# A change to a kernel

A Trainium2 kernel in Tile. Each change is traced through the code before it is run; then its result is given, and at the end why.

## The inputs

From the reference program:

~~~python
kernel_name = 'mk_recurrent_d1_jaxref_r4_487fc5'
def setup_inputs(seed: int=0):
    np.random.seed(seed)
    _w = jnp.asarray
    def _L0_attn_setup():
        import jax, jax.numpy as jnp
        import numpy as np
        HIDDEN = 512
        KEY = 512
        EPS = 1e-05
        key = jax.random.key(seed)
        k1, k2, k3 = jax.random.split(key, 3)
        B, S = (4, 512)
        x = jax.random.normal(k1, (B, S, HIDDEN), dtype=jnp.float32)
        bq = 1.0 / np.sqrt(HIDDEN)
        qkv = jax.random.uniform(k2, (HIDDEN, KEY * 3), minval=-bq, maxval=bq, dtype=jnp.float32)
        bo = 1.0 / np.sqrt(KEY)
        o_proj = jax.random.uniform(k3, (KEY, HIDDEN), minval=-bo, maxval=bo, dtype=jnp.float32)
        gamma = jnp.ones((HIDDEN,), dtype=jnp.float32)
        beta = jnp.zeros((HIDDEN,), dtype=jnp.float32)
        return {'x': x, 'qkv': qkv, 'o_proj': o_proj, 'gamma': gamma, 'beta': beta}
    _L0_attn_in = _L0_attn_setup()
    def _L0_ffn_setup():
        import jax, jax.numpy as jnp
        import numpy as np
        E, TOP_K, D, H = (8, 2, 512, 352)
        B, S = (2, 512)
        key = jax.random.key(seed)
        ks = jax.random.split(key, 8)
        x = jax.random.normal(ks[0], (B, S, D), dtype=jnp.float32)
        gate_w = jax.random.normal(ks[1], (E, D), dtype=jnp.float32) * (1.0 / np.sqrt(D))
        gate_b = jax.random.normal(ks[2], (E,), dtype=jnp.float32) * 0.01
        bias = jnp.zeros((E,), dtype=jnp.float32)
        w1 = jax.random.normal(ks[3], (E, H, D), dtype=jnp.float32) * (1.0 / np.sqrt(D))
        b1 = jax.random.normal(ks[4], (E, H), dtype=jnp.float32) * 0.01
        w2 = jax.random.normal(ks[5], (E, D, H), dtype=jnp.float32) * (1.0 / np.sqrt(H))
        b2 = jax.random.normal(ks[6], (E, D), dtype=jnp.float32) * 0.01
        return {'x': x, 'gate_w': gate_w, 'gate_b': gate_b, 'bias': bias, 'w1': w1, 'b1': b1, 'w2': w2, 'b2': b2}
    _L0_ffn_in = _L0_ffn_setup()
    _d = {'L0_attn_x': _L0_attn_in['x'], 'L0_attn_qkv': _L0_attn_in['qkv'], 'L0_attn_o_proj': _L0_attn_in['o_proj'], 'L0_attn_gamma': _L0_attn_in['gamma'], 'L0_attn_beta': _L0_attn_in['beta'], 'L0_ffn_gate_w': _L0_ffn_in['gate_w'], 'L0_ffn_gate_b': _L0_ffn_in['gate_b'], 'L0_ffn_bias': _L0_ffn_in['bias'], 'L0_ffn_w1': _L0_ffn_in['w1'], 'L0_ffn_b1': _L0_ffn_in['b1'], 'L0_ffn_w2': _L0_ffn_in['w2'], 'L0_ffn_b2': _L0_ffn_in['b2']}
    _x0 = _d['L0_attn_x']
    _d['L0_attn_x'] = jax.random.normal(jax.random.fold_in(jax.random.key(seed), 1), (2, 2048, 512), dtype=_x0.dtype)
    del _x0
    return _d
~~~

## The kernel

This version passes the check below. Parts that the changes do not touch are left out, as marked.

~~~python
import math
from contextlib import ExitStack
import concourse.bass as bass
import concourse.tile as tile
from concourse import mybir
from concourse.bass import ts
from concourse.masks import make_identity
from concourse._compat import with_exitstack
F32 = mybir.dt.float32
BF16 = mybir.dt.bfloat16
I32 = mybir.dt.int32
U16 = mybir.dt.uint16
# ... lines 13 to 16 left out
DRAM = bass.MemoryType.DRAM
P = 128
# ... lines 19 to 21 left out
def gated_attention_moe(
    ctx: ExitStack,
    tc: tile.TileContext,
    x: bass.AP,
    qkv_t: bass.AP,
    o_proj: bass.AP,
    gamma: bass.AP,
    beta: bass.AP,
    gate_wt: bass.AP,
    gate_b: bass.AP,
    gate_bias: bass.AP,
    w1_t: bass.AP,
    b1_t: bass.AP,
    w2_t: bass.AP,
    b2: bass.AP,
    out: bass.AP,
):
    nc = tc.nc
    B, S, D = x.shape
    E, _, H = w1_t.shape
    KEY = o_proj.shape[0]
    NT = B * S // P
    BT = 4
    TB = BT * P
    NB = NT // BT
    NBB = S // TB
    ND = D // P
    NK = KEY // P
    HCH = [(h, min(P, H - h)) for h in range(0, H, P)]
    NH = len(HCH)
    HL = HCH[-1][1]
    HALF = P // 2
    PAIRS = (2 * NT * P - E * 3 * HALF) // (2 * P)
    FULL = (2 * NT * P - E * HALF) // P
    NS = -(-((2 * NT * P + E * (HALF - 1)) // HALF) // 2)
    NSP = NS + NS % 2
    NM = NS - 2
    NJ = FULL + 2 * (NS - FULL)
    assert HL < P and HL % 32 == 0 and D == 512 and TB == 512
    AHEAD_OF_PAIRS = 7
    order = list(range(2 * PAIRS, 2 * PAIRS + AHEAD_OF_PAIRS)) + list(range(2 * PAIRS))
    order += list(range(len(order), NS))
    paired = range(AHEAD_OF_PAIRS, AHEAD_OF_PAIRS + 2 * PAIRS)
    assert paired.stop <= FULL
    xb = x.rearrange("b (n p) d -> p (b n) d", p=P)
    ob = out.rearrange("b (n p) d -> p (b n) d", p=P)
    dram = ctx.enter_context(tc.tile_pool(name="dram", bufs=1, space=DRAM))
    Q = P // 4
# ... lines 70 to 76 stand in the diff
    v_d = [dram.tile([P, BT, D], F32, name=f"v_d{b}") for b in range(NB)]
    zu_rows = zu_d.rearrange("(n p) d -> p n d", p=P)
    def to_planes(queue, dst, src):
        queue.dma_start(
            out=dst.rearrange("n j p e -> p (n j) e"),
            in_=src.rearrange("p n (j e) -> p (n j) e", j=4),
        )
    def from_planes(queue, dst, src):
        queue.dma_start(out=dst, in_=src.rearrange("n j (b i) e -> (j b) n (i e)", i=4))
    def turn_blocks(dst, src, rows="b i"):
        nc.vector.transpose(
            dst.rearrange(f"p c ({rows}) -> p i c b", i=4),
            src.rearrange("p (i c a) -> p i c a", i=4, a=Q),
        )
    y_rows = y_d.rearrange("(n p) d -> p n d", p=P)
    const = ctx.enter_context(tc.tile_pool(name="const", bufs=1))
    ident = const.tile([P, P], F32, name="ident")
    make_identity(nc, ident)
    gam = const.tile([P, ND], F32, name="gam")
    bet = const.tile([P, ND], F32, name="bet")
    posi = [const.tile([P, NT], I32, name=f"posi{k}") for k in range(2)]
    share = [const.tile([P, 1, NT], F32, name=f"share{k}") for k in range(2)]
    toki = const.tile([P, NSP], I32, name="toki")
    eidi = const.tile([P, NJ], I32, name="eidi")
    used = const.tile([P, 1], I32, name="used")
    b1sel = const.tile([P, NH, NJ], F32, name="b1sel")
    xscale = const.tile([P, NT], F32, name="xscale")
    xshift = const.tile([P, NT], F32, name="xshift")
    def rstd_of(pool, v, n, tag):
        def small(t):
            return pool.tile([P, BT, n], F32, name=f"{t}_{tag}", tag=f"{t}_{tag}")
        sd = small("sd")
        nc.scalar.activation(sd, v, AF.Sqrt)
        r = small("r")
        nc.vector.reciprocal(r, sd)
        c = small("c")
        nc.vector.tensor_tensor(c, r, r, ALU.mult)
        nc.vector.tensor_tensor(c, c, v, ALU.mult)
        nc.vector.tensor_scalar(c, c, -0.5, 1.5, ALU.mult, ALU.add)
        rr = small("rr")
        nc.vector.tensor_tensor(rr, r, c, ALU.mult)
        return rr
    wp = ctx.enter_context(ExitStack())
    stage_a = ExitStack()
    right = lambda st, **k: st.enter_context(tc.tile_pool(side="right", **k))
    psum = lambda st, **k: st.enter_context(tc.tile_pool(space=PSUM, **k))
    kp = right(stage_a, name="kp", bufs=BT)
    mp = right(stage_a, name="mp", bufs=1)
    stg = right(stage_a, name="stg", bufs=4)
    ps_p = psum(stage_a, name="ps_p", bufs=1)
    banks = [ps_p.tile([P, TB], F32, name=f"bank_{k}", tag=f"bank_{k}") for k in "abcd"]
    wqk = mp.tile([P, ND, D], F32, name="wqk")
    wvo = mp.tile([P, ND, D], F32, name="wvo")
    norm_a = ExitStack()
    xp = right(norm_a, name="xp", bufs=2)
    zp = right(norm_a, name="zp", bufs=BT)
    ztp = right(norm_a, name="ztp", bufs=1)
    zup = right(norm_a, name="zup", bufs=1)
    sm = right(norm_a, name="sm", bufs=2)
    ps_t = psum(norm_a, name="ps_t", bufs=2)
    ps_g = psum(norm_a, name="ps_g", bufs=1)
    z_all = zp.tile([P, BT, D], F32, name="z_all", bufs=1)
    z_own = zp.tile([P, BT, D], F32, name="z_own", bufs=1)
    xin = {}
    def load(b):
        xt = xp.tile([P, BT, D], F32, name=f"x_{b}", tag="x")
        for t in range(BT):
            queue = nc.scalar if b == 0 and t % 2 else nc.sync
            queue.dma_start(out=xt[:, t, :], in_=xb[:, b * BT + t, :])
        xin[b] = xt
    GW = P // ND
    gw = mp.tile([P, ND, GW], F32, name="gw")
    nc.vector.memset(gw, 0.0)
    b1s = const.tile([P, NH, E], F32, name="b1s")
    nc.vector.memset(b1s, 0.0)
    gb = mp.tile([P, E, 1], F32, name="gb")
    gbias = mp.tile([P, E, 1], F32, name="gbias")
    def fill_rows():
        for k in range(NM, NS):
            nc.sync.dma_start(out=y_rows[:, k, :], in_=xin[0][:, k - NM, :])
    def load_small():
# ... lines 158 to 169 stand in the diff
    w2p = wp.enter_context(tc.tile_pool(name="w2p", bufs=1, reuse_waits="tile"))
    raw = w1p.tile([P, E * ND * H], F32, name="raw", tag="w1")
    arena = w2p.tile([P, E * NH * D], F32, name="arena", tag="w2")
    w1 = []
    def load_w1(e):
        if e == 0:
            w1.append(w1p.tile([P, E, ND, H], F32, name="w1", tag="w1"))
        nc.sync.dma_start(
            out=w1[0][:, e, :, :], in_=w1_t[e].rearrange("(c p) h -> p c h", p=P)
        )
    srcs = [qkv_t[i * KEY : (i + 1) * KEY, :] for i in range(3)] + [o_proj]
    parts = [raw[:, ts(i, NK * D)].rearrange("p (c d) -> p c d", c=NK) for i in range(4)]
    def load_raw(c, pair):
        for i, queue in zip(pair, (nc.sync, nc.scalar)):
            cuts = (0, P, D) if c == 0 and i == 0 else (0, D)
            for at in (slice(*cut) for cut in zip(cuts, cuts[1:])):
                queue.dma_start(out=parts[i][:, c, at], in_=srcs[i][ts(c, P), at])
    def fold(dst, lhs, rhs, scale):
        pws = banks
        for c in range(NK):
            for r in range(ND):
                nc.tensor.matmul(
                    pws[r], lhsT=lhs[:, c, ts(r, P)], rhs=rhs[:, c, :],
                    start=(c == 0), stop=(c == NK - 1),
                )
        for r in range(ND):
            nc.scalar.mul(dst[:, r, :], pws[r], scale)
    def quarters(w):
        return [w[:, 2 * j : 2 * j + 2, ts(i, D // 2)] for i in range(2) for j in range(2)]
    def lhs_sums(s, w, parts=range(4)):
        a11, a12, a21, a22 = quarters(w)
        of = (a21, a22, ALU.add), (s[:, 0], a11, ALU.subtract), (a11, a21, ALU.subtract), (a12, s[:, 1], ALU.subtract)
        for k in parts:
            nc.vector.tensor_tensor(s[:, k], *of[k])
    def rhs_sums(t, w, parts=range(4)):
        b11, b21, b12, b22 = quarters(w)
        of = (b12, b11), (b22, t[:, 0]), (b22, b12), (b21, t[:, 1])
        for k in parts:
            nc.vector.tensor_tensor(t[:, k], *of[k], ALU.subtract)
    def fold_by_seven(dst, lhs, rhs, s, t, meanwhile):
        a11, a12, a21, a22 = quarters(lhs)
        b11, b21, b12, b22 = quarters(rhs)
        bank_a, bank_b, bank_c, bank_d = banks
        outs = dst.rearrange("p (g r) d -> p g r d", g=2)
        def whole(bank):
            return bank.rearrange("p (r d) -> p r d", r=2)
        def multiply(bank, x, y, start=False):
            for r in range(2):
                for c in range(2):
                    nc.tensor.matmul(
                        whole(bank)[:, r, :], lhsT=x[:, c, ts(r, P)], rhs=y[:, c, :],
                        start=(start and r + c == 0), stop=(c == 1), skip_group_check=True,
                    )
        def keep(i, j, bank, fifth=None):
            out = outs[:, i, :, ts(j, D // 2)]
# ... lines 225 to 231 left out
        fifth = stg.tile([P, TB], F32, name="p5_fold", tag="stg")
# ... lines 233 to 256 left out
    def norm_stats(b):
        xt = xin[b]
        mv = sm.tile([P, BT, 2], F32, name=f"mv_{b}", tag="mv")
        for t in range(BT):
            st = sm.tile([P, 6], F32, name=f"st_{b}_{t}", tag="st")
            nc.vector.bn_stats(st, xt[:, t, :])
            nc.vector.bn_aggr(mv[:, t, :], st)
# ... lines 264 to 271 left out
    def norm_rows(b):
# ... lines 273 to 285 left out
        nc.vector.tensor_copy(xscale[:, ts(b, BT)], rs[:, :, 0])
        nc.vector.scalar_tensor_tensor(
            xshift[:, ts(b, BT)], mv[:, :, 0], -1.0, rs[:, :, 0], ALU.mult, ALU.mult
        )
        ratios[b] = ratio
        if b >= BY_TE:
            to_planes(nc.sync, z_d[ts(b, BT)], z_all)
# ... lines 293 to 298 left out
    def turn_rows(b):
        if b >= BY_TE:
            zuts[b] = zup.tile([P, BT, D], F32, name=f"zuT_{b}", tag="zuT")
            from_planes(nc.sync, zuts[b], z_d[ts(b, BT)])
    def own_rows(b):
        for t in range(BT):
            dst, src = z_own[:, t, :], z_all[:, t, :]
            if b < BY_TE:
                dst = dst.rearrange("p (j c a) -> p c j a", j=4, c=ND)
                src = src.rearrange("p (c j a) -> p c j a", j=4, c=ND)
                own = ratios[b][:, t, :].unsqueeze(2).unsqueeze(3).to_broadcast([P, ND, 4, Q])
# ... lines 310 to 312 left out
    def store_rows(b):
        nc.sync.dma_start(out=zu_rows[:, ts(b, BT), :], in_=z_own)
    def keys(b):
        zT = ztp.tile([P, ND, TB], F32, name=f"zT_{b}", tag="zT")
        kT = kp.tile([P, ND, TB], F32, name=f"kT_{b}", tag="kT")
        if b < BY_TE:
            for c in range(ND):
                pt = ps_t.tile([P, TB], F32, name=f"pz_{b}_{c}", tag="pt")
                for t in range(BT):
                    nc.tensor.transpose(pt[:, ts(t, P)], z_all[:, t, ts(c, P)], ident)
                nc.scalar.copy(zT[:, c, :], pt)
        else:
            zuT = zuts.pop(b)
            for t in range(BT):
                turn_blocks(zT[:, :, ts(t, P)], zuT[:, t, :])
        def scaled(c):
            nc.scalar.activation(
                kT[:, c, :], zT[:, c, :], AF.Identity,
                scale=gam[:, c : c + 1], bias=bet[:, c : c + 1],
# ... lines 332 to 350 left out
    def score(b):
        zT = zts.pop(b)
        pg = ps_g.tile([P, TB], F32, name=f"pg_{b}", tag="pg")
# ... lines 354 to 359 left out
    def sum_scores(b):
        part = zp.tile([P, TB], F32, name=f"part_{b}", tag="part", bufs=1)
        nc.scalar.copy(part, pgs.pop(b))
        pgs[b] = part
    def keep_scores(b):
        part, ratio = pgs.pop(b), ratios.pop(b)
        pgt = ps_g.tile([P, BT, ND, GW], F32, name=f"pgt_{b}", tag="pgt")
        for t in range(BT):
            nc.tensor.transpose(
                pgt[:, t, :, :].rearrange("p c e -> p (c e)"), part[:, ts(t, P)], ident
# ... lines 370 to 374 left out
        nc.vector.tensor_tensor(
            sc[:, :, ts(b, BT)], sums,
            ratio.rearrange("p t o -> p o t").to_broadcast([P, E, BT]), ALU.mult,
        )
    def unit(b, u):
# ... lines 380 to 382 left out
        for c in range(ND):
            if u < ND:
                nc.tensor.matmul(
                    po, lhsT=wqk[:, c, ts(r, P)], rhs=kT[:, c, :],
                    start=(c == 0), stop=(c == ND - 1),
                )
            else:
                nc.tensor.matmul(
                    po, lhsT=kT[:, c, ts(r, P)], rhs=wvo[:, c, :],
                    start=(c == 0), stop=(c == ND - 1),
                )
        o = stg.tile([P, TB], F32, name=f"j_{b}_{u}", tag="stg")
# ... lines 395 to 399 left out
    NRAW = E * H // D
    HD = D // 2
    wsums, ksums = {}, {}
    areas = [arena[:, ts(i, ND * D)] for i in range(E * NH // ND)]
# ... lines 404 to 408 left out
    def key_sums(b):
        assert all(k != b for _, _, _, k in pending)
        s = ksums[b] = four(2 + b % 3)
        b11, b12, b21, b22 = (
            kts[b][:, 2 * i : 2 * i + 2, ts(j, HD)] for i in range(2) for j in range(2)
# ... lines 414 to 421 left out
        yield from ((0, k) for k in (1, 5, 2, 6))
# ... lines 423 to 427 left out
    def one_product(i, k):
        b, of_q = items[i]
        w, s, t = wqk if of_q else wvo, wsums["q" if of_q else "v"], ksums.get(b)
        a11, a12, a21, a22 = (w[:, 2 * j : 2 * j + 2, ts(i, HD)] for i in range(2) for j in range(2))
        b11, b12, b21, b22 = (
            kts[b][:, 2 * i : 2 * i + 2, ts(j, HD)] for i in range(2) for j in range(2)
        )
        if k == 2 and i in (first_late, first_late + 2):
            late_outs.append(kp.tile([P, ND * D], F32, name=f"so_{i}", tag="kT"))
        outs = (
            raw[:, ts(i % NRAW, ND * D)] if i < first_late
# ... lines 439 to 442 left out
        def multiply(bank, x, y, start=False):
            ps = bank.rearrange("p (r d) -> p r d", r=2)
            lhs, rhs = (x, y) if of_q else (y, x)
            for r in range(2):
                for c in range(2):
                    nc.tensor.matmul(
                        ps[:, r, :], lhsT=lhs[:, c, ts(r, P)], rhs=rhs[:, c, :],
                        start=(start and r + c == 0), stop=(c == 1), skip_group_check=True,
                    )
        def place(i, j):
            g, c = (i, j) if of_q else (j, i)
            return outs[:, g, :, ts(c, HD)]
        def whole(bank):
            return bank.rearrange("p (r d) -> p r d", r=2)
        def with_fifth(out, bank):
            nc.scalar.copy(out, whole(bank))
            deferred.append((made[0], nc.vector.tensor_tensor, (out, out, whole(FIFTH[i]), ALU.add)))
# ... lines 460 to 463 left out
        elif k == 5:
            multiply(bank_d, s[:, 0], t[:, 0], start=True)
            FIFTH[i] = stg.tile([P, TB], F32, name=f"p5_{i}", tag="stg")
# ... lines 467 to 491 left out
    GROUP = 8
    def route():
        with ExitStack() as rt:
            rp = rt.enter_context(tc.tile_pool(name="rp", bufs=1))
            hot = rt.enter_context(tc.tile_pool(name="hot", bufs=2))
# ... lines 497 to 522 left out
            nc.gpsimd.iota(half_i[:, :FULL], pattern=[[2, FULL]], base=0, channel_multiplier=0)
            nc.gpsimd.iota(
                half_i[:, FULL:], pattern=[[1, NJ - FULL]], base=2 * FULL, channel_multiplier=0
# ... lines 526 to 528 left out
            lane = counting("lane", [[1, Q], [Q, 4]], dt=BF16)
# ... lines 530 to 624 left out
            for k, past in enumerate(later):
# ... lines 626 to 632 left out
            def invert():
                at, which, k, t0 = groups.pop()
                for i in range(GROUP):
                    nc.tensor.matmul(
                        inv_p, lhsT=at[:, i, :], rhs=which[:, i, :, :],
                        start=(k == 0 and t0 + i == 0), stop=(k == 1 and t0 + i == NT - 1),
                    )
            for k, oh in enumerate((oh1, oh2)):
# ... lines 641 to 651 left out
                for t0 in range(0, NT, GROUP):
                    def along(v, n):
                        return v[:, t0 : t0 + GROUP].unsqueeze(2).to_broadcast([P, GROUP, n])
                    at = hot.tile([P, GROUP, P], BF16, name=f"at_{k}_{t0}", tag="at")
                    nc.vector.tensor_tensor(
                        at, lane.unsqueeze(1).to_broadcast([P, GROUP, P]),
# ... lines 658 to 669 left out
                    groups.append((at, which, k, t0))
# ... lines 671 to 688 left out
            for k in range(3):
# ... lines 690 to 695 left out
                begun.append(n)
# ... lines 697 to 708 left out
            for c in range(NH):
                nc.vector.tensor_tensor(
                    ge, mine_e, b1s[:, c, :].unsqueeze(1).to_broadcast(GS), ALU.mult
                )
                sum_e(b1sel[:, c, :])
# ... lines 714 to 722 left out
    def put(i, f, *args):
        between.setdefault(i, []).append((f, args))
# ... lines 725 to 728 left out
    for b in range(1, NB):
        at = begin[b]
        put(at, keys, b)
        put(at + 3, both, b)
        put(at + (4 if b == NB - 1 else 7), keep_scores, b)
# ... lines 734 to 745 left out
    in_order = ctx.enter_context(tc.manual_schedule())
    warm = ps_t.tile([P, TB], F32, name="warm", tag="pt")
# ... lines 748 to 773 left out
        key_sums(0)
    def rows_and_sums():
        norm_roots(1)
        norm_rows(1)
        weight_sums(wqk, "q")
    fold_by_seven(
        wvo, parts[2], parts[3], *fold_sums,
        [lambda: scale_some(2), lambda: scale_some(1), scale_last, rows_and_sums,
         lambda: score(0), lambda: sum_scores(0)],
    )
    weight_sums(wvo, "v")
    def pieces():
        n = 0
        for i, k in chain_of_products():
            if k is None:
                unit(*units.pop(next(j for j, (b, _) in enumerate(units) if b == SEVEN)))
                yield
                continue
            made[0] = n
            add_due()
            one_product(i, k)
            scale_next()
            n += 1
            if n * 4 // 7 > (n - 1) * 4 // 7:
                units.pop(0)
                yield
        while units:
            add_due(0)
            unit(*units.pop(0))
            while unstored:
                store(*unstored.pop(0))
            yield
    def sum_keys(i):
        b = i // (2 * ND) + 1
        if i == LAST:
            key_sums(SEVEN - 1)
        elif i % (2 * ND) == 4 and b < SEVEN - 1:
            if b == 1:
                scale_all()
            key_sums(b)
    projected = pieces()
    for i in range(LAST + 1):
        next(projected)
        for f, args in between.pop(i, []):
            f(*args)
        sum_keys(i)
    scale_all()
# ... lines 821 to 832 stand in the diff
    xhp = st.enter_context(tc.tile_pool(name="xhp", bufs=1))
    xs = xsp.tile([P, 4, D], F32, name="xs")
    xring = xhp.tile([P, 4, D], F32, name="xring")
    FIRST, SENT = 8, 6
    def gather(i):
        nc.gpsimd.indirect_dma_start(
            out=xs[:, (i + 1) % 4, :], out_offset=None, in_=zu_d,
            in_offset=bass.IndirectOffsetOnAxis(ap=toki[:, order[i] : order[i] + 1], axis=0),
        )
    w2_left = [4, 5, 6, 7, 0, 1, 2, 3]
    done = LAST
    W2_FROM = 2 * ND * (SEVEN - 1) + 4
    for n in route():
        for _ in range(n):
            next(projected)
            done += 1
            for f, args in between.pop(done, []):
                f(*args)
            sum_keys(done)
            if done >= W2_FROM:
                load_w2(w2_left.pop(0))
    att = ctx.enter_context(ExitStack())
    aks, aqs, avs = {}, {}, {}
    def fetch(store, pool, src, name, tag):
        def part(b, c):
            if c == 0:
                store[b] = pool().tile([P, src[b].shape[1], src[b].shape[2]], F32, name=f"{name}_{b}", tag=tag)
            nc.sync.dma_start(out=store[b][:, c, :], in_=src[b][:, c, :])
        return part
    def fetch_q(n, c):
        b, t = divmod(seq[2 * n] // 2, BT // 2)
        if c == 0:
            aqs[seq[2 * n] // 2] = qp2.tile([P, ND, 2 * P], F32, name=f"q2_{n}", tag="qT")
        half = slice(c * ND // 2, (c + 1) * ND // 2)
        nc.sync.dma_start(
            out=aqs[seq[2 * n] // 2][:, half, :], in_=qt_d[b][:, half, ts(t, 2 * P)]
        )
    assert B == 2 and NBB == 4
    seq = [t for t in reversed(range(NBB * BT))]
    seq += [NBB * BT + t for t in (8, 9, 0, 1, 6, 7, 2, 3, 4, 5, 10, 11, 12, 13, 14, 15)]
    assert all(seq[s] // 2 == seq[s + 1] // 2 for s in range(0, NT, 2))
    fetch_k = fetch(aks, lambda: kp2, kt_d, "k2", "kT")
    fetch_v = fetch(avs, lambda: vp, v_d, "v2", "v")
    NQ = 2
    early = [(fetch_q, 0, c) for c in range(2)]
# ... lines 878 to 889 stand in the diff
        assert k + n <= 4
        return slice(k, k + n)
    def turn(i, n=1):
# ... lines 893 to 899 stand in the diff
    def join(i):
        xT = xtp.tile([P, ND, P], F32, name=f"xT_{i}", tag="xT")
        turn_blocks(xT, xring[:, (i + 1) % 4, :], "i b")
        xts[i] = xT
    def places(i):
        if i < FULL:
            return [(slice(0, P), order[i])]
        return [(slice(k * HALF, (k + 1) * HALF), 2 * i - FULL + k) for k in range(2)]
    def expert(j, engine):
        return nc.values_load(
            eidi[0:1, j : j + 1], engines=[engine], min_val=0, max_val=E - 1,
            skip_runtime_bounds_check_because="a sum of E comparisons, the first of them true, less one",
        )
    def copy_w1(i):
        if i >= FULL:
            ev = expert(places(i)[1][1], mybir.EngineType.Activation)
            nc.scalar.copy(w1c, w1[0][:, bass.ds(ev, 1), :, :].rearrange("p o c h -> p (o c) h"))
    def copy_w2(i):
        if i >= FULL:
            ev = expert(places(i)[1][1], mybir.EngineType.DVE)
            for rows, c in ((P, slice(0, NH - 1)), (HL + 1, slice(NH - 1, NH))):
                nc.vector.tensor_copy(
                    w2c[:rows, c, :],
                    w2[:rows, bass.ds(ev, 1), c, :].rearrange("p o c d -> p (o c) d"),
                )
    def up(i):
        ev = experts[i] = expert(places(i)[0][1], mybir.EngineType.PE)
        xT = xts.pop(i)
        ph = ps_a.tile([P, TB], F32, name=f"ph_{i}", tag="a")[:, :H]
        for c in range(ND):
            rhs = [w1[0][:, bass.ds(ev, 1), c, :].rearrange("p o h -> p (o h)")]
            rhs += [w1c[:, c, :] for _ in places(i)[1:]]
            for k, (at, _) in enumerate(places(i)):
                nc.tensor.matmul(
                    ph[at, :], lhsT=xT[:, c, at], rhs=rhs[k],
                    start=(c == 0), stop=(c == ND - 1),
                )
        phs[i] = ph
    H2 = H // 2
    w1s, xsums = [], {}
    def w1_sums(e, i):
        if not w1s:
            w1s.append(wsp.tile([P, E, 4, ND // 2, H2], F32, name="w1s"))
        b11, b12, b21, b22 = (
            w1[0][:, e : e + 2, 2 * i : 2 * i + 2, ts(j, H2)] for i in range(2) for j in range(2)
        )
        t = [w1s[0][:, e : e + 2, k] for k in range(4)]
        x1, x2 = ((b12, b11), (b22, t[0]), (b22, b12), (b21, t[1]))[i]
        engine = nc.gpsimd if (e, i) == (0, 2) else nc.vector
        engine.tensor_tensor(t[i], x1, x2, ALU.subtract)
    def x_sums(i):
        q = wsp.tile([P, 3, ND // 2, P], F32, name=f"xs4_{i}", tag="xs4")
        (a11, a12), (a21, a22) = ([xts[i + k][:, 2 * j : 2 * j + 2] for j in range(2)] for k in range(2))
        s1, s2, s4 = (q[:, k] for k in range(3))
        for dst, x1, x2, op_ in (
            (s1, a21, a22, ALU.add), (a21, a11, a21, ALU.subtract),
            (s2, s1, a11, ALU.subtract), (s4, a12, s2, ALU.subtract),
        ):
            nc.vector.tensor_tensor(dst, x1, x2, op_)
        xsums[i] = s1, s2, a21, s4
    def up_pair(i):
        ev = experts[i] = experts[i + 1] = expert(order[i], mybir.EngineType.PE)
        (a11, a12), (_, a22) = ([xts[i + k][:, 2 * j : 2 * j + 2] for j in range(2)] for k in range(2))
        s1, s2, s3, s4 = xsums.pop(i)
        hs = [hu[:, (i + k + 1) % NHU, :H] for k in range(2)]
        (c11, c12), (c21, c22) = ([h[:, ts(j, H2)] for j in range(2)] for h in hs)
        def b(r, j):
            return lambda c: w1[0][:, bass.ds(ev, 1), 2 * r + c, ts(j, H2)]
        def t(k):
            return lambda c: w1s[0][:, bass.ds(ev, 1), k - 1, c, :]
        def made(x, y):
            ps = ps_a.tile([P, TB], F32, name="p7", tag="a")[:, :H2]
            for c in range(ND // 2):
                nc.tensor.matmul(
                    ps, lhsT=x[:, c], rhs=y(c).rearrange("p o h -> p (o h)"),
                    start=(c == 0), stop=(c == ND // 2 - 1),
                )
            return ps
        def add(out, x, y):
            nc.vector.tensor_tensor(out, x, y, ALU.add)
        nc.scalar.copy(c11, made(a11, b(0, 0)))
        p2 = made(a12, b(1, 0))
        add(c12, made(s2, t(2)), c11)
        add(c11, p2, c11)
        add(c21, made(s3, t(3)), c12)
        p5 = made(s1, t(1))
        add(c22, p5, c21)
        add(c12, p5, c12)
        add(c12, made(s4, b(1, 1)), c12)
        add(c21, made(a22, t(4)), c21)
        for k in range(2):
            del xts[i + k]
# ... lines 992 to 1006 stand in the diff
        ht = hts.pop(i)
        ev = experts.pop(i)
        py = ps_b.tile([P, D], F32, name=f"py_{i}", tag="b")
        for c, (_, hn) in enumerate(HCH):
            k = hn + 1 if c == NH - 1 else hn
            rhs = [w2[:k, bass.ds(ev, 1), c, :].rearrange("p o d -> p (o d)")]
            rhs += [w2c[:k, c, :] for _ in places(i)[1:]]
            for n, (at, _) in enumerate(places(i)):
                nc.tensor.matmul(
                    py[at, :], lhsT=ht[:k, c, at], rhs=rhs[n],
                    start=(c == 0), stop=(c == NH - 1),
                )
        pys[i] = py
    def keep_y(i, copy=nc.vector.tensor_copy):
        y = yp.tile([P, D], F32, name=f"y_{i}", tag="y")
        copy(y, pys.pop(i))
        nc.sync.dma_start(out=y_rows[:, order[i], :], in_=y)
    pys = {}
    sums_left = [(e, k) for e in range(0, E, 2) for k in range(4)]
    def experts_step(i):
# ... lines 1027 to 1038 stand in the diff
            at(gather, FIRST)
        if i + 1 not in xts:
# ... lines 1041 to 1073 stand in the diff
        if i + 2 in paired:
            x_sums(i + 2)
    widths, scored, halves, turned, sums, gates, outs = {}, {}, {}, {}, {}, {}, {}
    OUT = 4
    SCORED = (0, 1, 2, 3, 13, 14, 15)
    FAST = SCORED + (4,)
    def place(s):
        b, t = divmod(seq[s], BT)
        return b, t, b - b % NBB
    def begin_scores(s):
        b, t, first = place(s)
        widths[s] = [TB] * (b - first) + [(t + 1) * P]
        mx = sm.tile([P, NBB], F32, name=f"mx_{s}", tag="mx")
        nm = sm.tile([P, 1], F32, name=f"nm_{s}", tag="nm")
        scored[s] = mx, nm, []
    def room(s):
        longest = max(
            (place(k)[0] - place(k)[2]) * TB + (place(k)[1] + 1) * P for k in range(s % 4, NT, 4)
        )
        turned[s] = tp.tile([P, longest], F32, name=f"pT_{s}", tag=f"pT{s % 4}", bufs=1)
    def maximum(s, src, at):
        mx, _, pieces = scored[s]
        nc.vector.tensor_reduce(mx[:, len(pieces) : len(pieces) + 1], src, AX.X, ALU.max)
        pieces.append((src, at))
    def direct(s):
        return range(2 if s // 2 in SCORED else 0, len(widths[s]))
    def chunk_scores(s, j):
        b, t, first = place(s)
        w = widths[s][j]
        ps = ps_a.tile([P, TB], F32, name=f"ps_{s}_{j}", tag="a")
        for c in range(ND):
            nc.tensor.matmul(
                ps[:, :w], lhsT=aqs[seq[s] // 2][:, c, ts(t % 2, P)], rhs=aks[first + j][:, c, :w],
                start=(c == 0), stop=(c == ND - 1),
            )
        if first + j == b:
            nc.vector.tensor_tensor(ps[:, w - P : w], ps[:, w - P : w], keep, ALU.min)
        maximum(s, ps[:, :w], j * TB)
    kds = slice(0, ND // 2), slice(ND // 2, ND)
    qsums, bsums = {}, {}
    def query_sums(s, engine):
        q = qsums[s] = sq.tile([P, 4, ND // 2, P], F32, name=f"sq_{s}", tag="sq")
        (a11, a12), (a21, a22) = (
            [aqs[seq[s] // 2][:, d, ts(seq[s + i] % 2, P)] for d in kds] for i in range(2)
        )
        engine.tensor_tensor(q[:, 0], a21, a22, ALU.add)
        engine.tensor_tensor(q[:, 1], q[:, 0], a11, ALU.subtract)
        engine.tensor_tensor(q[:, 2], a11, a21, ALU.subtract)
        engine.tensor_tensor(q[:, 3], a12, q[:, 1], ALU.subtract)
    def block_sums(first, parts=(1, 2, 3, 4)):
        if 1 in parts:
            bsums[first] = kt.tile([P, 4, ND // 2, TB], F32, name=f"tk_{first}", tag="tk")
# ... lines 1126 to 1131 left out
    def fast_scores(s, pools, meanwhile=()):
        first = place(s)[2]
        (a11, a12), (a21, a22) = (
            [aqs[seq[s] // 2][:, d, ts(seq[s + i] % 2, P)] for d in kds] for i in range(2)
        )
        (b11, b12), (b21, b22) = ([aks[first + j][:, d, :] for j in range(2)] for d in kds)
        q, k = qsums.pop(s), bsums[first]
        (c11, c12), (c21, c22) = (
            [turned[s + i][:, ts(j, TB)].rearrange("p (j c a) -> p j c a", j=4, c=BT) for j in range(2)]
            for i in range(2)
        )
        meanwhile = list(meanwhile)
        count = [0]
        def made(x, y):
            pool, tag = pools[count[0] % len(pools)]
            count[0] += 1
            ps = pool.tile([P, TB], F32, name=f"p7_{s}_{count[0]}", tag=tag)
            for c in range(ND // 2):
                nc.tensor.matmul(
                    ps, lhsT=x[:, c], rhs=y[:, c], start=(c == 0), stop=(c == ND // 2 - 1)
                )
            return ps.rearrange("p (c j a) -> p j c a", j=4, c=BT)
        def add(out, x, y):
            nc.vector.tensor_tensor(out, x, y, ALU.add)
        def others(n):
            while meanwhile and n:
                f, *args = meanwhile.pop(0)
                f(*args)
                n -= 1
        p1 = made(a11, b11)
        if s == 2:
            nc.vector.tensor_copy(c11, p1)
        else:
            nc.scalar.copy(c11, p1)
        p2 = made(a12, b21)
        add(c12, made(q[:, 1], k[:, 1]), c11)
        add(c11, p2, c11)
        add(c21, made(q[:, 2], k[:, 2]), c12)
        p5 = made(q[:, 0], k[:, 0])
        add(c22, p5, c21)
        add(c12, p5, c12)
        others(1)
        add(c12, made(q[:, 3], b22), c12)
        maximum(s, turned[s][:, : 2 * TB], 0)
        others(1)
        add(c21, made(a22, k[:, 3]), c21)
        others(len(meanwhile))
    def end_scores(s):
        mx, nm, pieces = scored[s]
        nc.vector.tensor_reduce(nm, mx[:, : len(pieces)], AX.X, ALU.max, negate=True)
# ... lines 1182 to 1189 stand in the diff
                load_w2(w2_left.pop(0))
    while w2_left:
        load_w2(w2_left.pop(0))
    stage_a.close()
    yp = st.enter_context(tc.tile_pool(name="yp", bufs=2))
    sm = right(att, name="sm2", bufs=4)
    pairs_st = ExitStack()
    wsp = right(pairs_st, name="wsp", bufs=1)
    ps_b = psum(att, name="ps_b", bufs=3, reuse_waits="tile")
    ps_a = psum(att, name="ps_a", bufs=5, reuse_waits="tile")
    keep = sm.tile([P, P], F32, name="keep", tag="keep", bufs=1)
    nc.gpsimd.memset(keep, HUGE)
    nc.gpsimd.affine_select(
        out=keep, in_=keep, compare_op=ALU.is_ge, fill=-HUGE,
        base=0, pattern=[[-1, P]], channel_multiplier=1,
    )
    for i in range(NM):
        if i in paired:
            if (i - paired.start) % 2 == 0:
                pair_step(i)
            continue
        if i == paired.stop:
            pairs_st.close()
            right_st = lambda **k: right(reuse_waits="tile", **k)
            kp2 = right_st(st=att, name="kp2", bufs=NBB)
            qp2 = right_st(st=att, name="qp2", bufs=NQ)
            sq = right_st(st=att, name="sq", bufs=1)
            wcp = right_st(st=st, name="wcp", bufs=1)
            w1c = wcp.tile([P, ND, H], F32, name="w1c")
            w2c = wcp.tile([P, NH, D], F32, name="w2c")
        experts_step(i)
        if i < paired.start:
            if i + 1 == paired.start:
                join(i + 2)
                x_sums(i + 1)
        for _ in range(3):
            if i >= paired.stop and early:
                f, b, c = early.pop(0)
                f(b, c)
                if not early:
                    query_sums(0, nc.gpsimd)
    copy_w2(NM - DOWN)
    for s in range(2):
        begin_scores(s)
    for j in direct(0):
        chunk_scores(0, j)
    for i in range(NM, NM + DOWN + 2):
        experts_step(i)
    n_used = nc.values_load(used[0:1, 0:1], min_val=0, max_val=2 * NS)
    with tc.If(n_used > 2 * NM):
        for i in range(NM, NS):
            gather(i)
            turn(i)
            read_back(written)
            join(i)
# ... lines 1245 to 1251 stand in the diff
            keep_y(i)
    st.close()
    wp.close()
    left = lambda **k: att.enter_context(tc.tile_pool(reuse_waits="tile", **k))
    kt = left(name="kt", bufs=1)
    php = left(name="php", bufs=1)
    tp = left(name="tp", bufs=1)
    vp = left(name="vp2", bufs=NBB)
    cp = left(name="cp", bufs=1)
    op = left(name="op", bufs=2)
    def exponentials(s):
        _, nm, pieces = scored.pop(s)
        rs = sm.tile([P, NBB], F32, name=f"rs_{s}", tag="rs")
        sums[s], halves[s] = rs[:, : len(pieces)], []
        for j, (src, at) in enumerate(pieces):
            src_w = src.shape[1]
            end = at + src_w
            dst = turned[s][:, at:end]
            if src_w <= TB and not by_te(s):
                dst = dst.rearrange("p (j c a) -> p c j a", j=4, a=Q)
                src = src.rearrange("p (c j a) -> p c j a", j=4, a=Q)
            nc.scalar.activation(dst, src, AF.Exp, bias=nm, accum_out=rs[:, j : j + 1])
            if by_te(s):
                continue
            n = -(-src_w // TB)
            p_d = dram.tile([n, 4, P, src_w // n // 4], F32, name=f"p_d_{s}_{at}")
            to_planes(nc.scalar, p_d, turned[s][:, at:end].rearrange("p (n e) -> p n e", n=n))
            puT = php.tile([P, n, TB], F32, name=f"puT_{s}_{at}", tag=f"puT{n}", bufs=(2, 4)[n == 1])
            puT = puT[:, :, : src_w // n]
            from_planes(nc.sync, puT, p_d)
            halves[s] += [(puT[:, k, :], at + k * TB, src_w // n) for k in range(n)]
    def by_te(s):
        return sum(widths[s]) <= 3 * P
    def turn_p(s):
        n = sum(widths[s])
        pt = ps_a.tile([P, TB], F32, name=f"pt_{s}", tag="a")
        for k in range(n // P):
            nc.tensor.transpose(pt[:, ts(k, P)], turned[s][:, ts(k, P)], ident)
        nc.scalar.copy(turned[s][:, :n], pt[:, :n])
    def join_p(s):
        puT, k, w = halves[s].pop(0)
        turn_blocks(turned[s][:, k : k + w].rearrange("p (c q) -> p c q", q=P), puT)
    def values(s):
        po = ps_b.tile([P, D], F32, name=f"po_{s}", tag="b")
        product(po, s, 0, place_keys(s), slice(0, D))
        outs[s] = po
    def place_keys(s):
        return place(s)[1] + 1 + (place(s)[0] - place(s)[2]) * BT
    def product(dst, s, k0, k1, cols, start=True):
        first = place(s)[2]
        for k in range(k0, k1):
            nc.tensor.matmul(
                dst, lhsT=turned[s][:, ts(k, P)], rhs=avs[first + k // BT][:, k % BT, cols],
# ... lines 1305 to 1347 left out
    def bank(s, name):
        return ps_b.tile([P, D], F32, name=f"{name}_{s}", tag="b")
# ... lines 1350 to 1413 left out
    def gather_y(s):
        rows[s] = [op.tile([P, 2, D], F32, name=f"yg0_{s}", tag="yg0")]
        for i in range(2):
            rows[s].append(op.tile([P, D], F32, name=f"yg1_{s + i}", tag="yg1"))
            n = seq[s + i]
            for k, y in enumerate((rows[s][0][:, i, :], rows[s][-1])):
# ... lines 1420 to 1423 left out
    def gate(s):
        g, *ys = rows.pop(s)
        for i, y in enumerate(ys):
# ... lines 1427 to 1429 left out
            gates[s + i].append(g[:, i, :])
        nc.scalar.activation(g, g, AF.Silu)
    def attended(s):
        n = seq[s]
        o = outs[s] if s // 2 in FAST else op.tile([P, D], F32, name=f"o_{s}", tag="o", bufs=4)
        nc.scalar.activation(
            o, outs[s], AF.Identity, scale=sums[s], bias=xshift[:, n : n + 1]
# ... lines 1437 to 1476 left out
    ):
        for i, step in enumerate(steps):
            later.setdefault(step, []).append((f, b, (i + 1,)))
# ... lines 1480 to 1484 left out
    for s in range(NT + OUT + 2):
# ... lines 1486 to 1500 left out
        for k in range(NT):
            if k not in AHEAD:
                wait = 4 - k % 2 if k // 2 in FAST else 3
                if s == k + wait:
                    late.append((attended, k))
# ... lines 1506 to 1532 left out
        if s < NT and s % 2 == 0 and len(pair) == 2:
            pools = [(ps_a, "a")] * 5 + [(ps_b, "b"), (ps_a, "a")]
            if s < 3:
                pools = [(ps_b, "b")] * 3 + [(ps_a, "a")]
# ... lines 1537 to 1561 left out
        if s < NT:
            if s != 1:
                exponentials(s)
            if s % 2 == 0 and len(pair) == 2:
                maximum(s + 1, turned[s + 1][:, : 2 * TB], 0)
# ... lines 1567 to 1615 left out
def _layouts(i):
# ... lines 1617 to 1619 left out
    laid = {
# ... lines 1621 to 1629 left out
        "b1_t": a["L0_ffn_b1"].T,
        "w2_t": a["L0_ffn_w2"].transpose(0, 2, 1),
# ... lines 1632 to 1634 left out
def kernel(**inputs):
# ... lines 1636 to 1639 left out
    for name, a in _layouts(inputs).items():
        arrays[f"in_{name}_dram"] = a
        args.append(
            nc.dram_tensor(
# ... lines 1644 to 1647 left out
    args.append(nc.dram_tensor("out_0_dram", shape, F32, kind="ExternalOutput").ap())
# ... lines 1649 to 1652 left out
~~~

## The check

Each version is built for the chip and then run in the instruction-level simulator with its race detector on. The run must end, and the outputs must be finite and agree with the reference within bounds. A version can fail by a data race, a semaphore race, a deadlock, NaN or inf, wrong values, a read of memory that it has not written, or a refusal by the build. The simulator fills memory that was never written with NaN and refuses most reads of bytes that still belong to an earlier tile. Tile gives a tile its slot at its first write; tiles of one tag take their slots in the order in which the code first writes them, while other ready work may be reordered; a deadlock over slots is found when the kernel is built.

## Change 1, to the kernel above

~~~diff
--- before.py
+++ after.py
@@ -70,7 +70,6 @@
     zu_d = dram.tile([NT * P, D], F32, name="zu_d")
     z_d = dram.tile([NT, 4, P, P], F32, name="z_d")
     xs_d = dram.tile([NS, 4, P, P], F32, name="xs_d")
-    h_d = dram.tile([NS, 4, P, NH * Q], F32, name="h_d")
     y_d = dram.tile([NS * P, D], F32, name="y_d")
     kt_d = [dram.tile([P, ND, TB], F32, name=f"kt_d{b}") for b in range(NB)]
     qt_d = [dram.tile([P, ND, TB], F32, name=f"qt_d{b}") for b in range(NB)]
@@ -158,12 +157,8 @@
         nc.sync.dma_start(out=gam, in_=gamma)
         nc.sync.dma_start(out=bet, in_=beta)
         nc.sync.dma_start(out=gw[:, :, :E], in_=gate_wt.rearrange("(c p) e -> p c e", p=P))
-        for j in range(4):
-            n = min(NH, (H - j * NH * Q) // Q)
-            nc.sync.dma_start(
-                out=b1s[ts(j, Q), :n, :],
-                in_=b1_t[j * NH * Q : (j * NH + n) * Q, :].rearrange("(c a) e -> a c e", c=n),
-            )
+        for c, (h0, hn) in enumerate(HCH):
+            nc.sync.dma_start(out=b1s[:hn, c, :], in_=b1_t[h0 : h0 + hn, :])
         nc.sync.dma_start(out=gb[:, :, 0], in_=gate_b.to_broadcast([P, E]))
         nc.sync.dma_start(out=gbias[:, :, 0], in_=gate_bias.to_broadcast([P, E]))
     w1p = wp.enter_context(tc.tile_pool(name="w1p", bufs=1, reuse_waits="tile"))
@@ -821,12 +816,11 @@
     norm_a.close()
     w2 = arena.rearrange("p (e c d) -> p e c d", e=E, c=NH)
     def load_w2(e):
-        for j in range(4):
-            n = min(NH, (H - j * NH * Q) // Q)
-            nc.sync.dma_start(
-                out=w2[ts(j, Q), e, :n, :],
-                in_=w2_t[e, j * NH * Q : (j * NH + n) * Q, :].rearrange("(c a) d -> a c d", c=n),
-            )
+        full_rows = (NH - 1) * P
+        nc.sync.dma_start(
+            out=w2[:, e, : NH - 1, :], in_=w2_t[e, :full_rows, :].rearrange("(c p) d -> p c d", p=P)
+        )
+        nc.sync.dma_start(out=w2[:HL, e, NH - 1, :], in_=w2_t[e, full_rows:, :])
         nc.sync.dma_start(out=w2[HL : HL + 1, e, NH - 1, :], in_=b2[e : e + 1, :])
     st = ExitStack()
     xsp = st.enter_context(tc.tile_pool(name="xsp", bufs=1))
@@ -878,12 +872,12 @@
     early += [(fetch_k, b, c) for b in (2, 3, 0, 1) for c in range(ND)]
     early += [(fetch_q, 1, c) for c in range(2)]
     NHU = 4
-    DOWN = 4
+    DOWN = 3
     xtp = st.enter_context(tc.tile_pool(name="xtp", bufs=4))
-    hp = st.enter_context(tc.tile_pool(name="hp", bufs=4))
     htp = st.enter_context(tc.tile_pool(name="htp", bufs=1))
-    hu = htp.tile([P, NHU, NH * P], F32, name="hu")
-    huT = htp.tile([P, NHU, 4 * NH * Q], F32, name="huT")
+    hu = htp.tile([P, NHU, H], F32, name="hu")
+    NHT = 4
+    ht_all = htp.tile([P, NHT, NH, P], F32, name="ht_all")
     xts, phs, hts, experts = {}, {}, {}, {}
     def slots(i, n=1):
         k = (i + 1) % 4
@@ -893,7 +887,7 @@
         queue = nc.gpsimd if i < paired.start else nc.sync
         to_planes(queue, xs_d[i : i + n], xs[:, slots(i, n), :])
         written.append((nc.gpsimd if i < paired.start else nc.scalar, xring[:, slots(i, n), :], xs_d[i : i + n]))
-    written, written_h = [], []
+    written = []
     def read_back(which, but=0):
         while len(which) > but:
             from_planes(*which.pop(0))
@@ -992,15 +986,16 @@
     def send_h(i, n=1):
         if i in phs:
             nc.scalar.copy(hu[:, (i + 1) % NHU, :H], phs.pop(i))
-        to_planes(nc.gpsimd if n > 1 else nc.sync, h_d[i : i + n], hu[:, slots(i, n), :])
-        written_h.append((nc.scalar, huT[:, slots(i, n), :], h_d[i : i + n]))
     def join_h(i):
-        ht = hp.tile([P, NH, P], F32, name=f"ht_{i}", tag="ht")
-        turn_blocks(ht, huT[:, (i + 1) % NHU, :])
+        pt = ps_a.tile([P, TB], F32, name=f"ph_{i}", tag="a")
+        for c, (h0, hn) in enumerate(HCH):
+            nc.tensor.transpose(pt[:hn, ts(c, P)], hu[:, (i + 1) % NHU, h0 : h0 + hn], ident)
+        ht = ht_all[:, i % NHT]
         for c, (h0, hn) in enumerate(HCH):
             for at, j in places(i):
                 nc.scalar.activation(
-                    ht[:hn, c, at], ht[:hn, c, at], AF.Silu, bias=b1sel[:hn, c, j : j + 1]
+                    ht[:hn, c, at], pt[:hn, c * P + at.start : c * P + at.stop], AF.Silu,
+                    bias=b1sel[:hn, c, j : j + 1],
                 )
         hts[i] = ht
     def down(i):
@@ -1027,12 +1022,12 @@
         def at(f, k):
             if 0 <= i + k < NM:
                 f(i + k)
+        if i == paired.stop:
+            join_h(i - 2)
         if i != NM:
             at(copy_w2, -DOWN)
         if 0 <= i - DOWN - 1 < NM:
             keep_y(i - DOWN - 1, *[nc.scalar.copy] * (i < paired.start))
-        if i == paired.stop:
-            read_back(written_h)
         read_back(written, i < paired.stop + 2)
         at(turn, SENT)
         if i + FIRST >= 4:
@@ -1041,33 +1036,28 @@
             at(join, 1)
         for _ in range((2, 2, 1, 4, 3, 3, 1)[i] if 0 <= i < paired.start else 0):
             w1_sums(*sums_left.pop(0))
-        if i < FULL:
-            at(join_h, -2)
+        at(join_h, -1)
         at(up, 0)
         at(copy_w1, 1)
         at(send_h, 0)
-        if i >= FULL:
-            at(join_h, -2)
         at(down, -DOWN)
-        read_back(written_h, i < NM)
     def join_x(i):
         for k in range(2):
             join(i + k)
     def pair_step(i):
         read_back(written)
-        read_back(written_h)
         keep_y(i - DOWN - 1, nc.scalar.copy)
         turn(i + SENT, 2)
         for k in range(i + FIRST, min(i + FIRST + 2, NM)):
             gather(k)
+        for k in range(i - 2 if i > paired.start else i - 1, i):
+            join_h(k)
         if i > paired.start:
             join_x(i + 2)
         up_pair(i)
         if i == paired.start:
             join_x(i + 2)
         send_h(i, 2)
-        for k in range(2):
-            join_h(i - 2 + k)
         down(i - DOWN)
         keep_y(i - DOWN, nc.scalar.copy)
         down(i - DOWN + 1)
@@ -1182,8 +1172,7 @@
     for i in range(-SENT, 0):
         experts_step(i)
         if i == -1:
-            nc.gpsimd.memset(hu[:, :, H:], 0.0)
-            nc.gpsimd.memset(hu[:, :, H : H + 1], 1.0)
+            nc.gpsimd.memset(ht_all[HL : HL + 1, :, NH - 1, :], 1.0)
         for _ in range(min(2, len(units) - 1) if i < -1 else len(units)):
             next(projected)
             if w2_left:
@@ -1245,7 +1234,6 @@
             copy_w1(i)
             up(i)
             send_h(i)
-            read_back(written_h)
             join_h(i)
             copy_w2(i)
             down(i)
~~~

### Trace

1. The diff, hunk by hunk.
   - `h_d` (DRAM) goes.
   - `load_small` fills `b1s[:hn, c, :]` from `b1_t[h0 : h0 + hn, :]`, natural row order.
   - `load_w2` fills `w2` by 128-row chunks, the last of 96 rows.
   - `DOWN` 4→3; pool `hp` and tile `huT` go; `hu` becomes `[P, 4, H]`; `ht_all` `[P, 4, 3, 128]` is new; `written_h` goes.
   - `send_h` loses its DRAM trip; `join_h` transposes on TensorE into a tag "a" bank of `ps_a` and applies Silu from PSUM into `ht_all[:, i % 4]`.
   - `experts_step` and `pair_step` move the joins.
   - A memset writes 1.0 to `ht_all[96, :, 2, :]`.
   - The `If` block loses `read_back(written_h)`.

2. Constants. H=352, NH=3, HCH = (0,128),(128,128),(256,96), HL=96. NT=32 gives PAIRS=(8192-1536)/256=26, FULL=(8192-512)/128=60, NS=ceil(135/2)=68, NM=66, `paired`=7..58 with stop=59.

3. Do hidden rows agree across `ht`, `b1sel` and `w2`? The old layout put h = 96j+32c+a at partition 32j+a, chunk c. The new transpose puts column `h0 + p` of `hu` at partition p, chunk c. `w2[:, e, :2, :]` takes rows c·128+p, `w2[:96, e, 2, :]` takes 256..351, and `b1s` takes the same rows; `b1sel` multiplies `b1s` chunk by chunk with no partition move in the printed lines. `hu` columns come from `w1`, natural in both versions: the old first plane held h=0..95 directly. All three agree on one permutation.

4. Is the bias row still right? `load_w2` still writes `b2[e]` to `w2[96, e, 2, :]`, outside `w2[:96]`. `down` uses k=97 in chunk 2, so partition 96 of `ht` must be 1. Formerly `hu` column 352 supplied it. Now the memset writes partition 96 of all four slots after `experts_step(-1)`, and every Silu in chunk 2 writes `ht[:96, ...]` only. The one survives every reuse. GpSimd writes SBUF here, one partition from 96, legal. Rows 97..127 of chunk 2 are not loaded into `w2` and are unwritten in `ht_all`, and `ht[:k, c, at]` and `w2[:k, ...]` stop at 97; `copy_w2` copies `HL + 1` rows.

5. The transpose operands. `hu[:, slot, h0 : h0 + hn]` is [128, hn]; out is `pt[:hn, ts(c, P)]`, [hn, 128], fp32 against the 128×128 fp32 `ident`. The Trainium skill's TensorE page gives out = in.T @ identity, so K=128 and M=hn fit. Three outputs take columns 0..383 of one 2 KiB bank. Could a later `first_mm` destroy an earlier chunk? The PSUM page says it clears the bits, not the data, and nothing accumulates here. Silu reads `pt[:hn, ...]`, every byte written; for chunk 2 only 96 partitions. ScalarE may read PSUM, and the output is SBUF. For i ≥ FULL `at` is 0..63 or 64..127, so `at.start` and `at.stop` are set in both forms.

6. Name clash? `join_h` names its tile `ph_{i}`, as `up` does, on the same pool and tag. `made` already creates seven tiles per pair called "p7" on that tag, in the version that passes, so equal names are distinct tiles here.

7. Is each i joined exactly once, after its `hu`, before its `down`? Step i=0..6 joins i-1, so 0..5 by step 6. `pair_step(7)` takes `range(6, 7)`, joining 6. `pair_step(9)` joins 7, 8; a middle one, 31, joins 29, 30; the last, 57, joins 55, 56. `experts_step(59)` joins 57 by its special line, then 58 by `at(join_h, -1)`. Step 66 joins 65.
   Downs: step 6 does 3; pair 7 does 4, 5; pair 9 does 6, 7; pair 57 does 54, 55; step 59 does 56; step 68 does 65. Each was joined earlier: 4 at step 5, 5 at 6, 7 at pair 9 before `down(7)`, 56 at pair 57.
   `keep_y`: step 6 keeps 2, pair 7 keeps 3 and 4, pair 9 keeps 5 and 6, pair 57 keeps 53, 54, step 59 keeps 55, step 69 keeps 65. The tail range runs to NM+4=70, enough.

8. Does a four-slot `ht_all` get overwritten before use? `join_h(i-1)` at step i reuses the slot of i-5, whose `down` was at step i-2. Pair i writes slots last held by i-6 and i-5; pair i-2 did `down(i-5)`, and i-6 came earlier. Start: pair 7 joins 6, slot 2, prior holder 2, down at step 5. End: step 59 joins 57, 58, prior 53, 54; 54 went down in pair 57. Tile orders the write behind those matmul reads, since both touch the same tile bytes.

9. The same for `hu`. Step i writes slot (i+1)%4, held by i-4, joined at step i-3. Pair i writes slots of i-4 and i-3, joined in pair i-2; pair 7 overwrites 3 and 4, joined at steps 4 and 5. Step 59 writes slot 0, of 55, joined in pair 57. In pair i, the joined slots (i-1)%4 and i%4 are disjoint from the written (i+1)%4 and (i+2)%4. No read sees newer data.

10. `w2c` with DOWN=3: step 65 copies for 62 and downs 62; the explicit `copy_w2(NM - DOWN)` copies 63; step 66 skips the copy and downs 63; step 67 copies 64. The single buffer never skips an i.

11. Slots of `ps_a`, 5 banks: can the added tiles form a cycle? In a pair, two `pt` tiles are read by ScalarE directly after their transposes, before `up_pair`; those transposes depend on VectorE adds of the previous pair. `up_pair` tiles then wait only on those Silus and on its own ScalarE copy and adds. No edge runs back from a later TensorE instruction. At the tail `direct(0)` is `range(2, 4)`: two score banks stay held until `exponentials(0)`. Three remain, and join or `If` work needs `pt` and `ph` at most, each released by the following ScalarE op. It closes.

12. Lost waits: the removed `read_back(written_h)` ordered only `h_d` and `huT`, which no printed line names any more. `read_back(written)` for `xring` stays at the start of both steps. In the `If`, `send_h(i)` then `join_h(i)` is a direct `hu` dependency. SBUF shrinks: `hp` 6144 and `huT` 6144 bytes go, `ht_all` adds 6144, `hu` loses 512.

13. Early steps: for i=-6..-1, before `ps_a` exists, `at` blocks `join_h(i-1)`, `up` and `down`, so no new tile is asked of it too soon.

14. Weighing. Layout, join/down schedule, both rings, the constant row and bank supply all close. The riskiest new access is the reuse of `ht_all[:, i % NHT]` across the switch from pairs to singles, closed by `down(i - DOWN)` in the pair before. The forecast is that the check passes.

Verdict before the run: it passes the check (chance of passing: 88 in 100).

### Result

The version deadlocked.

~~~text
DeadlockException: Deadlock detected!
Tile ph_66_4565 (needed by I-4550, BassTileConditionalBlock from kernel.py::1228) is waiting for a slot of tag 'a' of pool 'ps_a' (bufs=5); only 2 of that tag's slots are held (by ps_0_2_4470, ps_0_3_4476), but this control-flow block can't start until as many are free as its body uses.
If the tiles on a line above must be live at the same time, raise bufs= for their tag or give some of them another tag.
  line 1637, in kernel: with tile.TileContext(nc) as tc:
~~~

## Trying a fix

The message says that the conditional block cannot start while `ps_0_2` and `ps_0_3` hold two of the five slots of tag 'a': it waits until as many slots are free as its body uses. The body runs i=66 and 67. `up` makes one `ph` per pass, and the changed `join_h` makes another with `pt = ps_a.tile(...)`, so four are used where two were. Only 5-2=3 are free. The two score tiles come from `chunk_scores(0, j)`, j=2 and 3, called before the block and read by `exponentials(0)` only after it. Quick release inside the body does not help. A repair must leave four slots free at entry. Moving these calls behind the block does that and keeps the TensorE transpose.

~~~diff
--- before.py
+++ after.py
@@ -1221,6 +1221,4 @@
     for s in range(2):
         begin_scores(s)
-    for j in direct(0):
-        chunk_scores(0, j)
     for i in range(NM, NM + DOWN + 2):
         experts_step(i)
@@ -1239,4 +1237,6 @@
             down(i)
             keep_y(i)
+    for j in direct(0):
+        chunk_scores(0, j)
     st.close()
     wp.close()
~~~

At block entry no score tile exists and all earlier `ph` tiles have been read, so four of five slots suffice; tag 'b' needs two of three. The scores use `aks`, `aqs` and `keep`, which stay live past the block, and they again hold two slots before the attention loop, as in the passing version. The remaining risk is a second fault of the new layout or schedule that the build stop hid; the traced slots and rows seem sound. Chance of passing: 85 in 100.

The patched version passed the check.

The run confirms that four "a" tiles fit once no score tile is held at block entry; the patched version was not run on a chip. The patch cures the fault for the check, keeps the TensorE transpose and places those scores after the last expert steps and the block. "A repair must leave four slots free" is too strong: one transpose on tag "b" would need three of each tag.

## Why change 1 failed

The rule that decides the case comes from the message: a conditional block starts only when its body's demand for slots of a tag can be met. Under `tc.manual_schedule()`, as in this kernel, tiles whose last read is written after the block free none before it.

Before the change `join_h` took no PSUM tile, so the two tiles from `up(i)` fitted beside the two score tiles.

On a chip. The build stops while the instructions are being ordered, so no program exists and nothing reaches a chip.

The trace in hindsight. Step 11 went wrong. It found the two held score banks and the three that remain, then wrote that "join or `If` work needs `pt` and `ph` at most, each released by the following ScalarE op". That assumes that slots freed inside the block can serve its later tiles while outside tiles stay held.

The block is scheduled as one discrete unit, and its demand is met before it starts. Unrolling `for i in range(NM, NS):` with the NM=66 and NS=68 of step 2 showed the shortage in the printed code. That the block waits for as many free slots as its body uses is stated only by the message.

Step 14's "bank supply all close" falls with it. Step 6 is right that equal names do not clash, though the tile name in the message therefore does not tell whether `up` or `join_h` made it. The recounts of steps 2, 7, 8, 9, 10 and 12 hold.

To carry over. When a change adds a pool tile to a helper that is also called inside a `tc.If`, and tiles of its tag are still held across the block, multiply it by the block's trips and compare the block's total per tag with `bufs` less those held tiles. Release inside the body does not lower that entry demand here.
